# Two-layer graph network: relation attention sums, then top-32 neighbour means, normalised

A Trainium2 kernel in raw Bass, and a series of changes to it. Each change is traced through the code, then its result is given.

Node features stay in SBUF in `x_sb`. A first pass over `NT` tiles, split over every engine but GpSimd by `over_tiles`, transposes and projects them into the DRAM table `table0` and fills `xT` and `dst_score`. Each layer then runs an edge loop over groups of `GT` columns of 128 edges: GpSimd gathers source rows into `rows`, VectorE builds one-hot destination matrices (with attention weights in the first layer), TensorE multiplies them into PSUM, and VectorE adds the result into a window of `sums`. A second tile pass joins the sums with the self-loop products, normalises, keeps the 32 largest hidden values per node and stores them in `table1`; a last pass normalises and writes `out`. Every crossing between engines is ordered by explicit semaphores, with slots taken by tile parity or by group number modulo 2 or 4; `known` drops at build time the waits and calls that the first and last tiles do not need.

## The inputs

The reference program's inputs, by name, type and shape:

~~~text
x: float32 [3125, 256]
src: int32 [53125]
dst: int32 [53125]
edge_type_200: int32 [53125]
L0_gnn_rel_emb: float32 [200, 256]
L0_gnn_weight_neighbor: float32 [256, 256]
L0_gnn_a: float32 [768, 1]
L0_gnn_W3: float32 [768, 768]
L0_gnn_loop_weight: float32 [256, 256]
L0_gnn_evolve_loop_weight: float32 [256, 256]
L1_gnn_W_self: float32 [256, 256]
L1_gnn_W_neigh: float32 [256, 256]
~~~

## The kernel

This version passes the check below.

~~~python
from contextlib import ExitStack
import concourse.bass as bass
from concourse import mybir
def gnn_two_layers(nc, x, src, dst, etype, rel_emb, w_neighbor, a, w3, loop_w, evolve_w, w_self, w_neigh, out):
    f32, i32 = mybir.dt.float32, mybir.dt.int32
    ALU, ACT, AX = mybir.AluOpType, mybir.ActivationFunctionType, mybir.AxisListType
    RMAX = bass.bass_isa.ReduceOp.max
    P = 128
    N, D = x.shape
    E = src.shape[0]
    R = rel_emb.shape[0]
    KD = D // P
    NT = -(-N // P)
    TAIL = N - (NT - 1) * P
    NPAD = NT * P
    EFULL = E // P
    EREM = E - EFULL * P
    GT = 8
    SLOTS = 4
    NG = -(-(EFULL + 1) // (GT * SLOTS)) * SLOTS
    ITERS = NG // SLOTS
    NE = NG * GT
    LOOK = 2
    RC = 4
    RP = NE // RC
    STAGES = NG + LOOK
    ROW0 = 272
    NACC = N + P
    TOPK = 32
    EPS = 1e-5
    LOWEST = -3.4028234663852886e38
    MAXPASS = NT
    table0 = nc.dram_tensor("table0", (NPAD, ROW0), f32).ap()
    table1 = nc.dram_tensor("table1", (NPAD, D), f32).ap()
    ctx = ExitStack()
    with ctx:
        def sb(name, shape, dt=f32):
            return ctx.enter_context(nc.sbuf_tensor(name, shape, dt))
        def sem(name):
            return ctx.enter_context(nc.semaphore(name))
        ident = sb("ident", [P, P])
        iota = sb("iota", [P, 256])
        ones = sb("ones", [P, P])
        eps_t = sb("eps_t", [P, 1])
        x_sb = sb("x_sb", [P, NT, D])
        xT = sb("xT", [P, KD, NPAD])
        sums = sb("sums", [P, 4, NACC])
        dst_score = sb("dst_score", [P, NACC])
        rel_score = sb("rel_score", [P, R])
        rows = sb("rows", [P, SLOTS, GT, ROW0])
        hot_dst = sb("hot_dst", [P, 2, GT, P])
        hot_rel = sb("hot_rel", [P, 2, GT, 256])
        w_tab = sb("w_tab", [P, KD, D + 1])
        w_loops = sb("w_loops", [P, KD, 2 * D])
        w_l1 = sb("w_l1", [P, KD, 2 * D])
        w_vec = sb("w_vec", [P, 6])
        wd_bc = sb("wd_bc", [P, KD, P])
        rel_tab = sb("rel_tab", [P, 2, D + 1])
        tabs = sb("tabs", [P, 3, STAGES * GT])
        dst_f = sb("dst_f", [P, NE])
        idx_tab = sb("idx_tab", [P, STAGES * GT], i32)
        tab_slot = sb("tab_slot", [P, SLOTS, 3, GT])
        idx_slot = [sb(f"idx_slot{s}", [P, GT], i32) for s in range(SLOTS)]
        span_in = sb("span_in", [P, 2, NG])
        span = sb("span", [P, 2, NG])
        base0 = sb("base0", [P, NG])
        base_cur = sb("base_cur", [P, NG])
        base_i = sb("base_i", [P, 1 + NG], i32)
        flags = sb("flags", [P, 8])
        passes_i = sb("passes_i", [P, 1], i32)
        score_dst = sb("score_dst", [P, 2, GT])
        score_rel = sb("score_rel", [P, 2, GT])
        sc = sb("sc", [P, 2, 6, GT])
        r_deg = sb("r_deg", [P, NT])
        node_slots = sb("node_slots", [P, 4, D])
        xs = node_slots[:, 0:2, :]
        xTs = node_slots[:, 2:4, :].rearrange("p u (c n) -> p u c n", c=KD)
        products = node_slots[:].rearrange("p a f -> p (a f)")[:, 0:GT * R // 2].bitcast(mybir.dt.bfloat16).rearrange(
            "p (k r) -> p k r", k=GT)
        tab_out = sb("tab_out", [P, 2, ROW0])
        col = sb("col", [P, 2, 8])
        bn = sb("bn", [P, 2, 6])
        mv = sb("mv", [P, 2, 2])
        a_bc = hot_dst[:, 0, :, :].rearrange("p k n -> p (k n)")[:, 0:3 * D]
        rows_flat = rows[:].rearrange("p s k w -> p (s k w)")
        flat_used = [0]
        def in_rows(*shape):
            n = 1
            for d in shape:
                n *= d
            at = flat_used[0]
            flat_used[0] += n
            assert flat_used[0] <= SLOTS * GT * ROW0
            names = "abcd"[:len(shape)]
            return rows_flat[:, at:at + n].rearrange(f"p ({' '.join(names)}) -> p {' '.join(names)}",
                                                     **dict(zip(names, shape)))
        w3_sb = in_rows(6, 3 * D)
        rel_sb = in_rows(2, D)
        relT = in_rows(KD, 256)
        wr_bc = in_rows(KD, P)
        iota_i = in_rows(256).bitcast(i32)
        edge_rows = in_rows(3, RC, P).bitcast(i32)[0:RP]
        flat_used[0] = 0
        x1Ts = in_rows(2, D)
        acc_s = in_rows(2, 4, P)
        yb = in_rows(2, 3, D)
        x1s = in_rows(2, D)
        hn = in_rows(2, D)
        work = in_rows(2, D)
        sparse = in_rows(2, D)
        edge_f = hot_rel[:, :, :, :].rearrange("p s k w -> p (s k w)")[0:RP, 0:3 * RC * P].rearrange(
            "p (a c i) -> p a c i", a=3, c=RC)
        top8 = sb("top8", [P, 2, 8])
        ps = [ctx.enter_context(nc.psum_tensor(f"ps{b}", [P, 512], f32)) for b in range(8)]
        s_ident = sem("s_ident")
        s_pads = sem("s_pads")
        s_ones = sem("s_ones")
        s_edges = sem("s_edges")
        s_rel = sem("s_rel")
        s_w3 = sem("s_w3")
        s_wn = sem("s_wn")
        s_x = sem("s_x")
        s_w = sem("s_w")
        s_zero = sem("s_zero")
        s_edge_f = sem("s_edge_f")
        s_edge_t = sem("s_edge_t")
        s_span = sem("s_span")
        s_spanned = sem("s_spanned")
        s_passes = sem("s_passes")
        s_wvec = sem("s_wvec")
        s_relT = sem("s_relT")
        s_relT_sb = sem("s_relT_sb")
        s_relp = sem("s_relp")
        s_setup = sem("s_setup")
        s_xs = sem("s_xs")
        s_xt = sem("s_xt")
        s_xTs = sem("s_xTs")
        s_xT = sem("s_xT")
        s_tab_ps = sem("s_tab_ps")
        s_tab_sb = sem("s_tab_sb")
        s_t0 = [sem(f"s_t0_{u}") for u in range(2)]
        s_acc = sem("s_acc")
        s_agg = sem("s_agg")
        s_mask = sem("s_mask")
        s_loopm = sem("s_loopm")
        s_joined = sem("s_joined")
        s_var = sem("s_var")
        s_std = sem("s_std")
        s_rstd = sem("s_rstd")
        s_x1 = sem("s_x1")
        s_x1t = sem("s_x1t")
        s_x1T = sem("s_x1T")
        s_l1 = sem("s_l1")
        s_hn = sem("s_hn")
        s_res = sem("s_res")
        s_sparse = sem("s_sparse")
        s_t1 = [sem(f"s_t1_{u}") for u in range(2)]
        s_rezero = sem("s_rezero")
        s_facc = sem("s_facc")
        s_fagg = sem("s_fagg")
        s_fvar = sem("s_fvar")
        s_fstd = sem("s_fstd")
        s_frstd = sem("s_frstd")
        s_fout = sem("s_fout")
        s_out = [sem(f"s_out{u}") for u in range(2)]
        class Layer:
            def __init__(self, tag):
                self.base = sem(f"base_ready{tag}")
                self.staged = sem(f"staged{tag}")
                self.allowed = sem(f"allowed{tag}")
                self.gathered = [sem(f"gathered{tag}_{s}") for s in range(SLOTS)]
                self.hot_rel = sem(f"hot_rel{tag}")
                self.score = sem(f"score{tag}")
                self.alpha = sem(f"alpha{tag}")
                self.hot_dst = sem(f"hot_dst{tag}")
                self.summed = sem(f"summed{tag}")
                self.added = sem(f"added{tag}")
        L0, L1 = Layer("0"), Layer("1")
        def over_tiles(eng, step):
            for T in range(4):
                step(T, T % 2, T // 2)
            with eng.Fori(0, (NT - 7) // 2) as it:
                step(it * 2 + 4, 0, it + 2)
                step(it * 2 + 5, 1, it + 2)
            for T in range(NT - 3, NT):
                step(T, T % 2, T // 2)
        def known(T, test):
            return isinstance(T, int) and test(T)
        def free_of(eng, done, T):
            if not known(T, lambda t: t < 2):
                eng.wait_ge(done, T - 1)
        def tile_cols(T):
            return bass.ds(T * P, P)
        block = ctx.enter_context(nc.Block())
        @block.sync
        def _(sp):
            sp.wait_ge(s_pads, 5)
            for k, e in enumerate((dst, src, etype)):
                whole = (RC - 1) * RP * P
                sp.dma_start(edge_rows[:, k, 0:RC - 1, :],
                             e[0:whole].rearrange("(c r i) -> r c i", c=RC - 1, i=P)).then_inc(s_edges, 16)
                more = EFULL - (RC - 1) * RP
                sp.dma_start(edge_rows[0:more, k, RC - 1, :],
                             e[whole:EFULL * P].rearrange("(r i) -> r i", i=P)).then_inc(s_edges, 16)
                sp.dma_start(edge_rows[more:more + 1, k, RC - 1, 0:EREM],
                             e[EFULL * P:E].rearrange("(r i) -> r i", r=1)).then_inc(s_edges, 16)
            sp.dma_start(w3_sb, w3.rearrange("(c p) k -> p c k", p=P)).then_inc(s_w3, 16)
            sp.dma_start(a_bc, a.rearrange("k o -> o k").broadcast_to([P, 3 * D])).then_inc(s_w3, 16)
            sp.dma_start(rel_sb[:, 0, :], rel_emb[0:P, :]).then_inc(s_rel, 16)
            sp.dma_start(rel_sb[0:R - P, 1, :], rel_emb[P:R, :]).then_inc(s_rel, 16)
            sp.dma_start(w_tab[:, :, 0:D], w_neighbor.rearrange("(c p) f -> p c f", p=P)).then_inc(s_wn, 16)
            sp.dma_start(x_sb[:, 0:NT - 1, :], x[0:(NT - 1) * P, :].rearrange("(t p) f -> p t f", p=P)).then_inc(s_x, 16)
            sp.dma_start(x_sb[0:TAIL, NT - 1, :], x[(NT - 1) * P:N, :]).then_inc(s_x, 16)
            sp.dma_start(w_loops[:, :, 0:D], loop_w.rearrange("(c p) f -> p c f", p=P)).then_inc(s_w, 16)
            sp.dma_start(w_loops[:, :, D:2 * D], evolve_w.rearrange("(c p) f -> p c f", p=P)).then_inc(s_w, 16)
            sp.dma_start(w_l1[:, :, 0:D], w_self.rearrange("(c p) f -> p c f", p=P)).then_inc(s_w, 16)
            sp.dma_start(w_l1[:, :, D:2 * D], w_neigh.rearrange("(c p) f -> p c f", p=P)).then_inc(s_w, 16)
            def store_table0(T, u, before):
                sp.wait_ge(s_tab_sb, T + 1)
                sp.dma_start(table0[tile_cols(T), :], tab_out[:, u, :]).then_inc(s_t0[u], 16)
            over_tiles(sp, store_table0)
            def store_table1(T, u, before):
                sp.wait_ge(s_sparse, T + 1)
                sp.dma_start(table1[tile_cols(T), :], sparse[:, u, :]).then_inc(s_t1[u], 16)
            over_tiles(sp, store_table1)
            def store_out(T, u, before):
                sp.wait_ge(s_fout, T + 1)
                if known(T, lambda t: t == NT - 1):
                    sp.dma_start(out[(NT - 1) * P:N, :], x1s[0:TAIL, u, :]).then_inc(s_out[u], 16)
                else:
                    sp.dma_start(out[tile_cols(T), :], x1s[:, u, :]).then_inc(s_out[u], 16)
            over_tiles(sp, store_out)
            sp.wait_ge(s_out[0], 16 * ((NT + 1) // 2))
            sp.wait_ge(s_out[1], 16 * (NT // 2))
        @block.gpsimd
        def _(pool):
            for k, pad in enumerate((N, 0, 0)):
                pool.memset(edge_rows[:, k, RC - 1, :], pad).then_inc(s_pads, 1)
            pool.memset(rel_sb, 0.0).then_inc(s_pads, 1)
            pool.memset(x_sb[:, NT - 1, :], 0.0).then_inc(s_pads, 1)
            pool.memset(ident[:], 0.0).then_inc(s_ident, 1)
            pool.iota(iota_i, pattern=[[1, 256]], base=0, channel_multiplier=0).then_inc(s_ones, 1)
            pool.wait_ge(s_ident, 1)
            pool.affine_select(out=ident[:], in_=ident[:], compare_op=ALU.not_equal, fill=1.0, base=0,
                               pattern=[[-1, P]], channel_multiplier=1).then_inc(s_ident, 1)
            pool.memset(dst_score[:, NPAD:NACC], 0.0).then_inc(s_zero, 1)
            pool.wait_ge(s_span, 1)
            pool.partition_all_reduce(span[:].rearrange("p a g -> p (a g)"),
                                      span_in[:].rearrange("p a g -> p (a g)"), P, RMAX).then_inc(s_spanned, 1)
            pool.memset(sums[:], 0.0).then_inc(s_zero, 1)
            def gather(L, table, width):
                pool.wait_ge(s_passes, 1)
                n_pass = pool.value_load(passes_i[0:1, 0:1], min_val=1, max_val=MAXPASS)
                with pool.Fori(0, n_pass) as p:
                    with pool.Fori(0, ITERS) as it:
                        for s in range(SLOTS):
                            g = it * SLOTS + s
                            pool.wait_ge(L.staged, p * STAGES + g + 1)
                            pool.wait_ge(L.summed, p * NG + g + 1)
                            pool.sem_inc(L.allowed, 1)
                            for k in range(GT):
                                pool.indirect_dma_start(
                                    out=rows[:, s, k, 0:width], out_offset=None, in_=table,
                                    in_offset=bass.IndirectOffsetOnAxis(ap=idx_slot[s][:, k:k + 1], axis=0),
                                ).then_inc(L.gathered[s], 16)
            pool.wait_ge(s_t0[0], 16 * ((NT + 1) // 2))
            pool.wait_ge(s_t0[1], 16 * (NT // 2))
            gather(L0, table0, ROW0)
            pool.wait_ge(s_acc, NT)
            pool.memset(sums[:, 0:KD, :], 0.0).then_inc(s_rezero, 1)
            pool.wait_ge(s_t1[0], 16 * ((NT + 1) // 2))
            pool.wait_ge(s_t1[1], 16 * (NT // 2))
            gather(L1, table1, D)
        @block.scalar
        def _(act):
            def first_copy_in(T, u):
                free_of(act, s_xt, T)
                nc.scalar.copy(xs[:, u, :], x_sb[:, bass.ds(T, 1), :].rearrange("p t f -> p (t f)")
                               ).then_inc(s_xs, 1)
            def first(T, u, before):
                if not known(T, lambda t: t == NT - 1):
                    first_copy_in(T + 1, 1 - u)
                act.wait_ge(s_xt, T + 1)
                free_of(act, s_tab_ps, T)
                free_of(act, s_xT, T)
                nc.scalar.copy(xTs[:, u, :, :].rearrange("p c n -> p (c n)"), ps[6 + u][:, 0:D]).then_inc(s_xTs, 1)
            act.wait_ge(s_x, 32)
            first_copy_in(0, 0)
            over_tiles(act, first)
            def stage(L, s, g):
                nc.scalar.copy(idx_slot[s][:], idx_tab[:, bass.ds(g * GT, GT)])
                nc.scalar.copy(tab_slot[:, s, :, :], tabs[:, :, bass.ds(g * GT, GT)]).then_inc(L.staged, 1)
            act.wait_ge(s_passes, 1)
            n_pass = act.value_load(passes_i[0:1, 0:1], min_val=1, max_val=MAXPASS)
            with act.Fori(0, n_pass) as p:
                act.wait_ge(L0.base, p + 1)
                stage(L0, 0, 0)
                stage(L0, 1, 1)
                with act.Fori(0, ITERS) as it:
                    for s in range(SLOTS):
                        g = it * SLOTS + s
                        act.wait_ge(L0.summed, p * NG + g + SLOTS - 1)
                        stage(L0, (s + LOOK) % SLOTS, g + LOOK)
                        act.wait_ge(L0.staged, p * STAGES + g + 1)
                        for k in range(GT):
                            nc.scalar.activation(hot_rel[:, s % 2, k, 0:R], iota[:, 0:R], ACT.Abs,
                                                 bias=tab_slot[:, s, 2, k:k + 1])
                        act.drain()
                        nc.scalar.activation(hot_rel[:, s % 2, :, 0:R], hot_rel[:, s % 2, :, 0:R], ACT.Relu,
                                             bias=ones[:, 0:1], scale=-1.0).then_inc(L0.hot_rel, 1)
                        act.wait_ge(L0.score, p * NG + g + 1)
                        nc.scalar.activation(sc[:, s % 2, 2, :], sc[:, s % 2, 1, :], ACT.Exp).then_inc(L0.alpha, 1)
            def copy_sums(T, u):
                free_of(act, s_agg, T)
                nc.scalar.copy(xTs[:, u, :, :], xT[:, :, tile_cols(T)])
                nc.scalar.copy(acc_s[:, u, :, :], sums[:, :, tile_cols(T)]).then_inc(s_acc, 1)
            def middle(T, u, before):
                act.wait_ge(s_mask, T + 1)
                nc.scalar.activation(yb[:, u, 0, :], ps[2 + u][:, 0:D], ACT.Identity, scale=col[:, u, 0:1]).then_inc(s_loopm, 1)
                if not known(T, lambda t: t + 2 >= NT):
                    copy_sums(T + 2, u)
                act.wait_ge(s_var, T + 1)
                nc.scalar.activation(col[:, u, 3:4], mv[:, u, 1:2], ACT.Sqrt, bias=eps_t[:]).then_inc(s_std, 1)
                act.wait_ge(s_rstd, T + 1)
                nc.scalar.activation(x1s[:, u, :], yb[:, u, 2, :], ACT.Identity, bias=col[:, u, 5:6],
                                     scale=col[:, u, 4:5]).then_inc(s_x1, 1)
                act.wait_ge(s_x1t, T + 1)
                free_of(act, s_l1, T)
                nc.scalar.copy(x1Ts[:, u, :], ps[4 + u][:, 0:D]).then_inc(s_x1T, 1)
                act.wait_ge(s_l1, T + 1)
                free_of(act, s_sparse, T)
                nc.scalar.copy(hn[:, u, :], ps[6 + u][:, D:2 * D]).then_inc(s_hn, 1)
            act.wait_ge(L0.added, n_pass * (NG + 1) + 1)
            copy_sums(0, 0)
            copy_sums(1, 1)
            over_tiles(act, middle)
            with act.Fori(0, n_pass) as p:
                act.wait_ge(L1.base, p + 1)
                stage(L1, 0, 0)
                stage(L1, 1, 1)
                with act.Fori(0, ITERS) as it:
                    for s in range(SLOTS):
                        g = it * SLOTS + s
                        act.wait_ge(L1.summed, p * NG + g + SLOTS - 1)
                        stage(L1, (s + LOOK) % SLOTS, g + LOOK)
            def copy_last(T, u):
                free_of(act, s_fagg, T)
                nc.scalar.copy(acc_s[:, u, 0:KD, :], sums[:, 0:KD, tile_cols(T)]).then_inc(s_facc, 1)
            def last(T, u, before):
                act.wait_ge(s_fvar, T + 1)
                nc.scalar.activation(col[:, u, 3:4], mv[:, u, 1:2], ACT.Sqrt, bias=eps_t[:]).then_inc(s_fstd, 1)
                if not known(T, lambda t: t + 2 >= NT):
                    copy_last(T + 2, u)
                act.wait_ge(s_frstd, T + 1)
                if not known(T, lambda t: t < 2):
                    act.wait_ge(s_out[u], 16 * before)
                nc.scalar.activation(x1s[:, u, :], yb[:, u, 2, :], ACT.Identity, bias=col[:, u, 5:6],
                                     scale=col[:, u, 4:5]).then_inc(s_fout, 1)
            act.wait_ge(L1.added, n_pass * (NG + 1) + 1)
            copy_last(0, 0)
            copy_last(1, 1)
            over_tiles(act, last)
        @block.tensor
        def _(pe):
            pe.wait_ge(s_ident, 2)
            pe.wait_ge(s_edge_f, 1)
            for k in range(3):
                for c in range(RC):
                    last = nc.tensor.transpose(ps[k][:, c * RP:(c + 1) * RP], edge_f[:, k, c, :], ident[0:RP, 0:RP])
            last.then_inc(s_edge_t, 1)
            pe.wait_ge(s_rel, 32)
            for r in range(2):
                for c in range(KD):
                    last = nc.tensor.transpose(ps[3][:, (2 * c + r) * P:(2 * c + r + 1) * P],
                                               rel_sb[:, r, c * P:(c + 1) * P], ident[:])
            last.then_inc(s_relT, 1)
            pe.wait_ge(s_relT_sb, 1)
            pe.wait_ge(s_wn, 16)
            for r in range(2):
                for c in range(KD):
                    last = nc.tensor.matmul(ps[4][:, r * D:(r + 1) * D], relT[:, c, r * P:(r + 1) * P],
                                            w_tab[:, c, 0:D], start=(c == 0), stop=(c == KD - 1))
            pe.wait_ge(s_wvec, 1)
            for c in range(KD):
                last = nc.tensor.matmul(ps[5][:, 0:R], wr_bc[:, c, :], relT[:, c, 0:R],
                                        start=(c == 0), stop=(c == KD - 1))
            last.then_inc(s_relp, 1)
            def transpose_x(T, u):
                pe.wait_ge(s_xs, T + 1)
                free_of(pe, s_xTs, T)
                for c in range(KD):
                    last = nc.tensor.transpose(ps[6 + u][:, c * P:(c + 1) * P], xs[:, u, c * P:(c + 1) * P], ident[:])
                last.then_inc(s_xt, 1)
            def first(T, u, before):
                if not known(T, lambda t: t == NT - 1):
                    transpose_x(T + 1, 1 - u)
                pe.wait_ge(s_xTs, T + 1)
                free_of(pe, s_tab_sb, T)
                for c in range(KD):
                    nc.tensor.matmul(ps[0 + u][:, 0:D + 1], xTs[:, u, c, :], w_tab[:, c, :],
                                     start=(c == 0), stop=(c == KD - 1))
                for c in range(KD):
                    last = nc.tensor.matmul(ps[2 + u][:, 0:P], wd_bc[:, c, :], xTs[:, u, c, :],
                                            start=(c == 0), stop=(c == KD - 1))
                last.then_inc(s_tab_ps, 1)
            pe.wait_ge(s_setup, 1)
            transpose_x(0, 0)
            over_tiles(pe, first)
            pe.sem_inc(L0.summed, SLOTS)
            pe.sem_inc(L1.summed, SLOTS)
            pe.wait_ge(s_passes, 1)
            n_pass = pe.value_load(passes_i[0:1, 0:1], min_val=1, max_val=MAXPASS)
            with pe.Fori(0, n_pass) as p:
                with pe.Fori(0, ITERS) as it:
                    for s in range(SLOTS):
                        g = it * SLOTS + s
                        pe.wait_ge(L0.added, p * (NG + 1) + g + 1)
                        pe.wait_ge(L0.hot_rel, p * NG + g + 1)
                        pe.wait_ge(L0.hot_dst, p * NG + g + 1)
                        for q in range(4):
                            for k in range(GT):
                                left = (rows[:, s, k, q * P:(q + 1) * P] if q < KD
                                        else hot_rel[:, s % 2, k, (q - KD) * P:(q - KD + 1) * P])
                                last = nc.tensor.matmul(ps[s % 2][:, q * P:(q + 1) * P], left, hot_dst[:, s % 2, k, :],
                                                        start=(k == 0), stop=(k == GT - 1))
                        last.then_inc(L0.summed, 1)
            def node_products(T, u):
                pe.wait_ge(s_acc, T + 1)
                if not known(T, lambda t: t < 2):
                    pe.wait_ge(s_joined, T - 1)
                for r in range(2):
                    nc.tensor.matmul(ps[0 + u][:, 0:D + 1], acc_s[:, u, KD + r, :], rel_tab[:, r, :],
                                     start=(r == 0), stop=False)
                for c in range(KD):
                    nc.tensor.matmul(ps[0 + u][:, c * P:(c + 1) * P], acc_s[:, u, c, :], ident[:],
                                     start=False, stop=(c == KD - 1))
                for c in range(KD):
                    last = nc.tensor.matmul(ps[2 + u][:, :], xTs[:, u, c, :], w_loops[:, c, :],
                                            start=(c == 0), stop=(c == KD - 1))
                last.then_inc(s_agg, 1)
            def middle(T, u, before):
                if not known(T, lambda t: t == NT - 1):
                    node_products(T + 1, 1 - u)
                pe.wait_ge(s_x1, T + 1)
                free_of(pe, s_x1T, T)
                for c in range(KD):
                    last = nc.tensor.transpose(ps[4 + u][:, c * P:(c + 1) * P], x1s[:, u, c * P:(c + 1) * P], ident[:])
                last.then_inc(s_x1t, 1)
                pe.wait_ge(s_x1T, T + 1)
                free_of(pe, s_hn, T)
                free_of(pe, s_res, T)
                for c in range(KD):
                    last = nc.tensor.matmul(ps[6 + u][:, :], x1Ts[:, u, c * P:(c + 1) * P], w_l1[:, c, :],
                                            start=(c == 0), stop=(c == KD - 1))
                last.then_inc(s_l1, 1)
            pe.wait_ge(s_w, 64)
            node_products(0, 0)
            over_tiles(pe, middle)
            pe.wait_ge(s_joined, NT)
            with pe.Fori(0, n_pass) as p:
                with pe.Fori(0, ITERS) as it:
                    for s in range(SLOTS):
                        g = it * SLOTS + s
                        pe.wait_ge(L1.added, p * (NG + 1) + g + 1)
                        pe.wait_ge(L1.hot_dst, p * NG + g + 1)
                        pe.wait_ge(L1.gathered[s], (p * ITERS + it + 1) * GT * 16)
                        for q in range(KD):
                            for k in range(GT):
                                last = nc.tensor.matmul(ps[s % 2][:, q * P:(q + 1) * P],
                                                        rows[:, s, k, q * P:(q + 1) * P], hot_dst[:, s % 2, k, :],
                                                        start=(k == 0), stop=(k == GT - 1))
                        last.then_inc(L1.summed, 1)
            def last_rows(T, u, before):
                pe.wait_ge(s_facc, T + 1)
                free_of(pe, s_fvar, T)
                for c in range(KD):
                    last = nc.tensor.transpose(ps[2 + u][:, c * P:(c + 1) * P], acc_s[:, u, c, :], ident[:])
                last.then_inc(s_fagg, 1)
            over_tiles(pe, last_rows)
        @block.vector
        def _(dve):
            V = nc.vector
            def settle():
                dve.drain()
            V.memset(ones[:], 1.0)
            V.memset(eps_t[:], EPS)
            V.memset(tabs[:], 0.0)
            V.memset(idx_tab[:], 0)
            V.memset(tab_out[:], 0.0)
            V.memset(base_i[:], 0)
            dve.wait_ge(s_ones, 1)
            V.tensor_copy(iota[:], iota_i)
            dve.wait_ge(s_edges, 9 * 16)
            V.tensor_copy(edge_f[:, :, :, :].rearrange("r k c i -> r k (c i)"),
                          edge_rows[:, :, :, :].rearrange("r k c i -> r k (c i)")).then_inc(s_edge_f, 1)
            dve.wait_ge(s_w3, 32)
            for c in range(6):
                V.tensor_tensor_reduce(out=w3_sb[:, c, :], in0=w3_sb[:, c, :], in1=a_bc, scale=1.0, scalar=0.0,
                                       op0=ALU.mult, op1=ALU.add, accum_out=w_vec[:, c:c + 1])
            settle()
            V.tensor_copy(w_tab[:, :, D:D + 1].rearrange("p c o -> p (c o)"), w_vec[:, 0:2])
            for c in range(KD):
                V.tensor_scalar(wd_bc[:, c, :], ones[:], w_vec[:, 2 + c:3 + c], None, ALU.mult)
                last = V.tensor_scalar(wr_bc[:, c, :], ones[:], w_vec[:, 4 + c:5 + c], None, ALU.mult)
            last.then_inc(s_wvec, 1)
            dve.wait_ge(s_edge_t, 1)
            V.tensor_copy(dst_f[:], ps[0][:, 0:NE])
            V.tensor_copy(idx_tab[:, 0:NE], ps[1][:, 0:NE])
            V.tensor_copy(tabs[:, 1, 0:NE], ps[2][:, 0:NE])
            V.tensor_scalar(tabs[:, 2, 0:NE], ps[2][:, 0:NE], -1.0, None, ALU.mult)
            V.memset(hot_rel[:, :, :, R:256], 0.0)
            settle()
            V.tensor_reduce(span_in[:, 1, :], dst_f[:].rearrange("p (g k) -> p g k", k=GT), AX.X, ALU.max)
            V.tensor_reduce(base_cur[:], dst_f[:].rearrange("p (g k) -> p g k", k=GT), AX.X, ALU.min)
            settle()
            V.tensor_scalar(span_in[:, 0, :], base_cur[:], -1.0, None, ALU.mult).then_inc(s_span, 1)
            dve.wait_ge(s_relT, 1)
            V.tensor_copy(relT.rearrange("p c r -> p (c r)"), ps[3][:, :]).then_inc(s_relT_sb, 1)
            dve.wait_ge(s_relp, 1)
            V.tensor_copy(rel_tab[:, :, 0:D], ps[4][:, :].rearrange("p (r f) -> p r f", r=2))
            V.memset(rel_tab[:, :, D:D + 1], 1.0)
            V.tensor_copy(rel_score[:], ps[5][:, 0:R]).then_inc(s_setup, 1)
            dve.wait_ge(s_spanned, 1)
            V.tensor_tensor(base_cur[:], span[:, 0, :], span[:, 1, :], ALU.add)
            settle()
            V.reduce_max(flags[:, 0:1], base_cur[:], AX.X)
            settle()
            V.tensor_scalar(flags[:, 1:2], flags[:, 0:1], float(P), None, ALU.is_ge)
            V.tensor_scalar(flags[:, 2:3], flags[:, 0:1], float(P), None, ALU.is_lt)
            settle()
            V.tensor_scalar(passes_i[:], flags[:, 1:2], float(MAXPASS - 1), 1.0, ALU.mult, ALU.add)
            V.tensor_scalar(base0[:], span[:, 0, :], flags[:, 2:3], -1.0, ALU.mult, ALU.mult)
            settle()
            V.sem_inc(s_passes, 1)
            def first(T, u, before):
                dve.wait_ge(s_xTs, T + 1)
                V.tensor_copy(xT[:, :, tile_cols(T)], xTs[:, u, :, :]).then_inc(s_xT, 1)
                dve.wait_ge(s_tab_ps, T + 1)
                if not known(T, lambda t: t < 2):
                    dve.wait_ge(s_t0[u], before * 16)
                V.tensor_copy(tab_out[:, u, 0:D + 1], ps[0 + u][:, 0:D + 1])
                V.tensor_copy(dst_score[:, tile_cols(T)], ps[2 + u][:, 0:P]).then_inc(s_tab_sb, 1)
            over_tiles(dve, first)
            dve.wait_ge(s_zero, 2)
            dve.sem_inc(L0.added, 1)
            dve.sem_inc(L1.added, 1)
            n_pass = dve.value_load(passes_i[0:1, 0:1], min_val=1, max_val=MAXPASS)
            def begin_layer():
                V.tensor_copy(base_cur[:], base0[:])
                settle()
            def begin_pass(L, width):
                V.tensor_copy(base_i[:, 1:1 + NG], base_cur[:])
                V.memset(ps[1][:, 0:width * P], 0.0)
                V.tensor_tensor(tabs[:, 0, 0:NE].rearrange("p (g k) -> p g k", k=GT),
                                dst_f[:].rearrange("p (g k) -> p g k", k=GT),
                                base_cur[:].unsqueeze(2).broadcast_to([P, NG, GT]), ALU.subtract)
                settle()
                dve.sem_inc(L.base, 1)
            def add_window(L, p, g, s, width):
                base = dve.value_load(base_i[0:1, bass.ds(g, 1)], min_val=0, max_val=N)
                dve.wait_ge(L.added, p * (NG + 1) + g + 1)
                dve.wait_ge(L.summed, p * NG + g + SLOTS)
                win = sums[:, 0:width, bass.ds(base, P)]
                V.tensor_tensor(win, win, ps[(s + 1) % 2][:, 0:width * P].rearrange("p (q n) -> p q n", n=P),
                                ALU.add).then_inc(L.added, 1)
            def end_pass(L, p):
                dve.wait_ge(L.staged, (p + 1) * STAGES)
                V.tensor_scalar(base_cur[:], base_cur[:], float(P), None, ALU.add)
                settle()
            begin_layer()
            with dve.Fori(0, n_pass) as p:
                begin_pass(L0, 4)
                with dve.Fori(0, ITERS) as it:
                    for s in range(SLOTS):
                        g = it * SLOTS + s
                        b = s % 2
                        base = dve.value_load(base_i[0:1, bass.ds(g + 1, 1)], min_val=0, max_val=N)
                        dve.wait_ge(L0.staged, p * STAGES + g + 1)
                        dve.wait_ge(L0.summed, p * NG + g + SLOTS - 1)
                        for k in range(GT):
                            V.scalar_tensor_tensor(out=hot_dst[:, b, k, :], in0=iota[:, 0:P],
                                                   scalar=tab_slot[:, s, 0, k:k + 1],
                                                   in1=dst_score[:, bass.ds(base, P)], op0=ALU.is_equal,
                                                   op1=ALU.mult, accum_out=score_dst[:, b, k:k + 1])
                        for k in range(GT):
                            V.scalar_tensor_tensor(out=products[:, k, :], in0=iota[:, 0:R],
                                                   scalar=tab_slot[:, s, 1, k:k + 1], in1=rel_score[:],
                                                   op0=ALU.is_equal, op1=ALU.mult,
                                                   accum_out=score_rel[:, b, k:k + 1])
                        settle()
                        V.tensor_tensor(sc[:, b, 0, :], score_dst[:, b, :], score_rel[:, b, :], ALU.add)
                        settle()
                        dve.wait_ge(L0.gathered[s], (p * ITERS + it + 1) * GT * 16)
                        V.tensor_tensor(sc[:, b, 0, :], sc[:, b, 0, :], rows[:, s, :, D], ALU.add)
                        settle()
                        V.scalar_tensor_tensor(out=sc[:, b, 1, :], in0=sc[:, b, 0, :], scalar=0.01,
                                               in1=sc[:, b, 0, :], op0=ALU.mult, op1=ALU.max).then_inc(L0.score, 1)
                        add_window(L0, p, g, s, 4)
                        dve.wait_ge(L0.alpha, p * NG + g + 1)
                        V.tensor_scalar(sc[:, b, 3, :], sc[:, b, 2, :], 0.25, None, ALU.mult)
                        settle()
                        V.reciprocal(sc[:, b, 4, :], sc[:, b, 3, :])
                        settle()
                        V.tensor_tensor(sc[:, b, 5, :], sc[:, b, 3, :], sc[:, b, 4, :], ALU.mult)
                        settle()
                        for k in range(GT):
                            last = V.tensor_scalar(hot_dst[:, b, k, :], iota[:, 0:P], tab_slot[:, s, 0, k:k + 1],
                                                   sc[:, b, 5, k:k + 1], ALU.is_equal, ALU.mult)
                        last.then_inc(L0.hot_dst, 1)
                add_window(L0, p, NG, NG, 4)
                end_pass(L0, p)
            def top_rounds(u, rounds):
                for r in rounds:
                    source = hn[:, u, :] if r == 0 else work[:, u, :]
                    V.max(top8[:, u, :], source)
                    settle()
                    V.match_replace(work[:, u, :], top8[:, u, :], source, LOWEST)
                    settle()
            def top_begin(T, u):
                dve.wait_ge(s_l1, T + 1)
                dve.wait_ge(s_hn, T + 1)
                V.tensor_tensor(x_sb[:, bass.ds(T, 1), :].rearrange("p t f -> p (t f)"), x1s[:, u, :],
                                ps[6 + u][:, 0:D], ALU.add).then_inc(s_res, 1)
                top_rounds(u, (0, 1))
            def top_end(T, u, before):
                top_rounds(u, range(2, TOPK // 8))
                if not known(T, lambda t: t < 2):
                    dve.wait_ge(s_t1[u], before * 16)
                V.scalar_tensor_tensor(out=sparse[:, u, :], in0=work[:, u, :], scalar=LOWEST, in1=hn[:, u, :],
                                       op0=ALU.is_equal, op1=ALU.mult).then_inc(s_sparse, 1)
            def middle(T, u, before):
                dve.wait_ge(s_agg, T + 1)
                V.tensor_scalar(col[:, u, 0:1], ps[0 + u][:, D:D + 1], 0.0, None, ALU.is_gt)
                V.tensor_scalar(col[:, u, 1:2], ps[0 + u][:, D:D + 1], 0.0, None, ALU.is_le)
                V.tensor_scalar(col[:, u, 2:3], ps[0 + u][:, D:D + 1], 1.0, None, ALU.max)
                settle()
                V.reciprocal(r_deg[:, bass.ds(T, 1)], col[:, u, 2:3]).then_inc(s_mask, 1)
                dve.wait_ge(s_loopm, T + 1)
                V.scalar_tensor_tensor(out=yb[:, u, 1, :], in0=ps[2 + u][:, D:2 * D], scalar=col[:, u, 1:2],
                                       in1=yb[:, u, 0, :], op0=ALU.mult, op1=ALU.add)
                settle()
                V.scalar_tensor_tensor(out=yb[:, u, 0, :], in0=ps[0 + u][:, 0:D], scalar=0.0,
                                       in1=yb[:, u, 1, :], op0=ALU.max, op1=ALU.add).then_inc(s_joined, 1)
                settle()
                V.tensor_tensor(yb[:, u, 2, :], yb[:, u, 0, :],
                                x_sb[:, bass.ds(T, 1), :].rearrange("p t f -> p (t f)"), ALU.add)
                settle()
                V.bn_stats(bn[:, u, :], yb[:, u, 2, :])
                settle()
                V.bn_aggr(mv[:, u, :], bn[:, u, :]).then_inc(s_var, 1)
                if not known(T, lambda t: t == 0):
                    top_begin(T - 1, 1 - u)
                dve.wait_ge(s_std, T + 1)
                V.reciprocal(col[:, u, 4:5], col[:, u, 3:4])
                settle()
                V.tensor_scalar(col[:, u, 5:6], mv[:, u, 0:1], col[:, u, 4:5], -1.0, ALU.mult,
                                ALU.mult).then_inc(s_rstd, 1)
                if not known(T, lambda t: t == 0):
                    top_end(T - 1, 1 - u, before if u else before - 1)
            over_tiles(dve, middle)
            top_begin(NT - 1, 0)
            top_end(NT - 1, 0, NT // 2)
            begin_layer()
            dve.wait_ge(s_rezero, 1)
            with dve.Fori(0, n_pass) as p:
                begin_pass(L1, KD)
                with dve.Fori(0, ITERS) as it:
                    for s in range(SLOTS):
                        g = it * SLOTS + s
                        dve.wait_ge(L1.staged, p * STAGES + g + 1)
                        dve.wait_ge(L1.summed, p * NG + g + SLOTS - 1)
                        V.tensor_tensor(hot_dst[:, s % 2, :, :], iota[:, 0:P].unsqueeze(1).broadcast_to([P, GT, P]),
                                        tab_slot[:, s, 0, :].unsqueeze(2).broadcast_to([P, GT, P]),
                                        ALU.is_equal).then_inc(L1.hot_dst, 1)
                        add_window(L1, p, g, s, KD)
                add_window(L1, p, NG, NG, KD)
                end_pass(L1, p)
            def last(T, u, before):
                dve.wait_ge(s_fagg, T + 1)
                free_of(dve, s_fout, T)
                V.scalar_tensor_tensor(out=yb[:, u, 2, :], in0=ps[2 + u][:, 0:D], scalar=r_deg[:, bass.ds(T, 1)],
                                       in1=x_sb[:, bass.ds(T, 1), :].rearrange("p t f -> p (t f)"),
                                       op0=ALU.mult, op1=ALU.add)
                settle()
                V.bn_stats(bn[:, u, :], yb[:, u, 2, :])
                settle()
                V.bn_aggr(mv[:, u, :], bn[:, u, :]).then_inc(s_fvar, 1)
                if not known(T, lambda t: t == 0):
                    normalise(T - 1, 1 - u)
            def normalise(T, u):
                dve.wait_ge(s_fstd, T + 1)
                V.reciprocal(col[:, u, 4:5], col[:, u, 3:4])
                settle()
                V.tensor_scalar(col[:, u, 5:6], mv[:, u, 0:1], col[:, u, 4:5], -1.0, ALU.mult,
                                ALU.mult).then_inc(s_frstd, 1)
            over_tiles(dve, last)
            normalise(NT - 1, 0)
_INS = ["x", "src", "dst", "edge_type_200", "L0_gnn_rel_emb", "L0_gnn_weight_neighbor", "L0_gnn_a", "L0_gnn_W3",
        "L0_gnn_loop_weight", "L0_gnn_evolve_loop_weight", "L1_gnn_W_self", "L1_gnn_W_neigh"]
def kernel(**inputs):
    import numpy as _np
    import concourse.bacc as _bacc
    from concourse import mybir as _mybir
    from concourse.bass_utils import run_bass_kernel_spmd as _run
    nc = _bacc.Bacc("TRN2", target_bir_lowering=False, num_devices=1)
    arrays, args = {}, []
    for name in _INS:
        arr = _np.ascontiguousarray(inputs[name])
        arrays[f"in_{name}_dram"] = arr
        args.append(nc.dram_tensor(f"in_{name}_dram", arr.shape, _mybir.dt.from_np(arr.dtype),
                                   kind="ExternalInput").ap())
    args.append(nc.dram_tensor("out_0_dram", tuple(inputs["x"].shape), _mybir.dt.float32,
                               kind="ExternalOutput").ap())
    gnn_two_layers(nc, *args)
    r = _run(nc, [arrays], core_ids=[0])
    return r.results[0]["out_0_dram"]
~~~

## The check

Each version is built for the chip and then run in the instruction-level simulator with its race detector on. The run must end, and the outputs must be finite and agree with the reference within bounds. A version can fail by a data race (a PSUM bank conflict among them), a semaphore race, a deadlock, NaN or inf, wrong values, a read of memory that it has not written, or a refusal by the build. The simulator fills memory that was never written with NaN and refuses most reads of bytes that still belong to an earlier tile.

## Change 1, to the kernel above

~~~diff
--- before.py
+++ after.py
@@ -177,11 +177,11 @@
                 self.added = sem(f"added{tag}")
         L0, L1 = Layer("0"), Layer("1")
         def over_tiles(eng, step):
-            for T in range(4):
-                step(T, T % 2, T // 2)
-            with eng.Fori(0, (NT - 7) // 2) as it:
-                step(it * 2 + 4, 0, it + 2)
-                step(it * 2 + 5, 1, it + 2)
+            step(0, 0, 0)
+            step(1, 1, 0)
+            with eng.Fori(0, (NT - 5) // 2) as it:
+                step(it * 2 + 2, 0, it + 1)
+                step(it * 2 + 3, 1, it + 1)
             for T in range(NT - 3, NT):
                 step(T, T % 2, T // 2)
         def known(T, test):
~~~

The change makes `over_tiles` write out two leading tiles instead of four and lets its `Fori` start at tile 2. Two things are to be checked: whether the head, the loop and the tail together visit each of the `NT` tiles once with matching `u` and `before`, and whether the waits that `known` no longer drops for tiles 2 and 3 and their neighbours ask for counts already reachable.

The call `normalise(NT - 1, 0)` gives the last tile slot 0, so NT is odd. The head covers tiles 0 and 1. The loop's (NT - 5) / 2 trips cover `it * 2 + 2` with u = 0 and `it * 2 + 3` with u = 1, tiles 2 to NT - 4, and `it + 1` equals T // 2 for both. The tail covers NT - 3 to NT - 1. The sum is NT, each tile once, with slots alternating throughout.

`known` is true only for a Python int, so inside the `Fori` every test is false. For the integers 2 and 3 the tests `t < 2`, `t == 0`, `t == NT - 1` and `t + 2 >= NT` were false as well, so their own waits keep their counts; `free_of` still asks T - 1.

The neighbour that changes is T - 1, in `top_end(T - 1, 1 - u, before if u else before - 1)`. At T = 2 it names tile 1, slot 1 and `before - 1` = `it` = 0, so the added wait asks `s_t1[1]` for 0 and passes. At T = 3 it asks `s_t1[0]` for 16, the single store of tile 0. Every count is reachable.

Verdict: it passes the check.

Result: the version passed the check.

## Change 2, on top of change 1

~~~diff
--- before.py
+++ after.py
@@ -387,6 +387,7 @@
             last.then_inc(s_relp, 1)
             def transpose_x(T, u):
                 pe.wait_ge(s_xs, T + 1)
+                free_of(pe, s_xT, T)
                 free_of(pe, s_xTs, T)
                 for c in range(KD):
                     last = nc.tensor.transpose(ps[6 + u][:, c * P:(c + 1) * P], xs[:, u, c * P:(c + 1) * P], ident[:])
~~~

The change adds a wait on `s_xT` to `transpose_x`, ahead of the transposes that the tensor engine writes into `ps[6 + u]`. Two things are to be checked: whether the vector engine can bring `s_xT` to `T - 1` without needing work the tensor engine issues after that wait, and whether `ps[6 + u]` is still rewritten only after the scalar engine's copy signalled by `s_xTs`.

TensorE calls `transpose_x(T, ...)` at the head of `first(T - 1)`, when all of `first(T - 2)` is already issued. For T of 2 or more the new line asks `s_xT` for T - 1, which is VectorE's copies of tiles 0 to T - 2. The copy of tile T - 2 waits for `s_xTs` at T - 1, raised by ScalarE after `s_xt` reaches T - 1, and `transpose_x(T - 2, ...)` raises that. Ahead of it on VectorE stands `first(T - 3)`, which needs `s_tab_ps` at T - 2 from TensorE's `first(T - 3)` and a store of tile T - 5. ScalarE's other waits there, `s_xt` at T - 2 in `first_copy_in` and `s_tab_ps` and `s_xT` at T - 3, name older tiles still. All of this precedes the new wait, so no circle forms; at T = 2 it needs the transpose of tile 0 and VectorE's setup, whose `s_edge_t`, `s_relT` and `s_relp` TensorE raises before `transpose_x(0, 0)` and whose `s_spanned` GpSimd raises after VectorE's own `s_span`.

`free_of(pe, s_xTs, T)` still follows and asks T - 1. The increment sits on ScalarE's copy that reads `ps[6 + u][:, 0:D]`, and an engine-attached increment fires on completion, as the Trainium skill's "PSUM — Partial Sum Buffer" states. Tile T - 2 used the same bank and has left it before the rewrite.

Verdict: it passes the check.

Result: the version passed the check.

## Change 3, on top of change 1

~~~diff
--- before.py
+++ after.py
@@ -124,6 +124,7 @@
         s_zero = sem("s_zero")
         s_edge_f = sem("s_edge_f")
         s_edge_t = sem("s_edge_t")
+        s_tabs = sem("s_tabs")
         s_span = sem("s_span")
         s_spanned = sem("s_spanned")
         s_passes = sem("s_passes")
@@ -282,7 +283,6 @@
                     first_copy_in(T + 1, 1 - u)
                 act.wait_ge(s_xt, T + 1)
                 free_of(act, s_tab_ps, T)
-                free_of(act, s_xT, T)
                 nc.scalar.copy(xTs[:, u, :, :].rearrange("p c n -> p (c n)"), ps[6 + u][:, 0:D]).then_inc(s_xTs, 1)
             act.wait_ge(s_x, 32)
             first_copy_in(0, 0)
~~~

The change removes the scalar engine's wait on `s_xT` before it writes `xTs[:, u]` in `first`, and declares a semaphore `s_tabs` that no engine uses. Two things are to be checked: whether the extra semaphore leaves the kernel within its semaphore budget, and whether the vector engine's copy of `xTs[:, u]` into `xT` is ordered before the overwrite two tiles later.

The declarations outside `Layer` make 54 semaphores, counting the pairs `s_t0`, `s_t1` and `s_out`; each `Layer` holds 13, four of them in `gathered`. With `s_tabs` that is 54 + 26 + 1 = 81, against the 256 per NeuronCore in the Trainium skill's "Trainium Architecture — The Big Picture". The budget holds.

Tile T's copy in ScalarE's `first` writes `xTs[:, u]`, which tile T - 2 filled. That fill has two readers: TensorE's matmuls, ending in `s_tab_ps`, and VectorE's `V.tensor_copy(xT[:, :, tile_cols(T)], xTs[:, u, :, :])`, ending in `s_xT`. The waits left are `s_xt` at T + 1 and `s_tab_ps` at T - 1, both raised by TensorE.

At T = 2 they cover the transposes of tiles 0 to 2 and the matmuls of tile 0. TensorE's `free_of(pe, s_tab_sb, T)` is skipped for tiles 0 and 1, so neither count carries any VectorE tile step. TensorE starts its tiles at `s_setup`, while VectorE then still has its wait for `s_spanned` ahead of its first tile. ScalarE can overwrite `xTs[:, 0]` in `node_slots` before VectorE has read tile 0 from it: a write unordered against an earlier read.

Verdict: it fails with a data race.

Result: the version failed with a data race.

~~~text
RaceCondition: Single-core race (core 0)
WRITE(node_slots) without proper synchronization with prior op READ(node_slots) which is DVE instruction #44, but this WRITE is only synchronized with DVE instructions through #37.
Prior Instruction I-1830 : DVE TensorCopy wait:S[s_xTs]>=1 out=[dt.float32@xT_set:[[6400, 128], [3200, 2], [1, 128]]] in=[dt.float32@node_slots_set+512:[[1024, 128], [1, 256]]]  update:S[s_xT]++1
Current Instruction I-607 : ACT TensorCopy wait:S[s_tab_ps]>=R[Activation_tmp_604] out=[dt.float32@node_slots_set+512:[[1024, 128], [1, 256]]] in=[dt.float32@ps6_set:[[512, 128], [1, 256]]]  update:S[s_xTs]++1
~~~
